# A change to a kernel

A Trainium2 kernel in raw Bass for eight cores. Each change is traced through the code before it is run; then its result is given, and at the end why.

## The kernel

This version passes the check below. Parts that the changes do not touch are left out, as marked.

~~~python
import contextlib
import itertools
import numpy as np
import ml_dtypes
import concourse.bass as bass
import concourse.mybir as mybir
from concourse.bass import IndirectOffsetOnAxis
from concourse.bass_utils import run_bass_kernel_spmd
F32 = mybir.dt.float32
BF16 = mybir.dt.bfloat16
F16 = mybir.dt.float16
I32 = mybir.dt.int32
U8 = mybir.dt.uint8
AF = mybir.ActivationFunctionType
ALU = mybir.AluOpType
AX = mybir.AxisListType.X
S, D, H, DK = 2048, 1024, 4, 256
NCH, NT, E, KTOP, FF = 16, 16, 8, 512, 2048
NPC = 48
EPS_L2, EPS_RMS, EPS_LN = 1e-6, 1e-5, 1e-5
class Sig:
    def __init__(self, sem, name, step, known):
        self.sem, self.name, self.step, self.n = sem, name, step, 0
        self.table, self.known = {}, known.get(name, {})
    def up(self, *key):
        self.n += self.step
        self.table[key] = self.n
        return self.step
    def at(self, *key):
        return self.known.get(key, 1)
class Arena:
    def __init__(self, ar, n):
        self.ar, self.n, self.placed = ar, n, []
    def alloc(self, name, elems, phases, dt=BF16):
        sz = ((elems if dt == BF16 else 2 * elems) + 1) // 2 * 2
        cands = sorted([(o, s) for (_, o, s, p) in self.placed if p & set(phases)])
        off = 0
        for (o, s) in cands:
            if off + sz <= o:
                break
            off = max(off, o + s)
        assert off + sz <= self.n, (name, off, sz, self.n)
        self.placed.append((name, off, sz, set(phases)))
        if dt == BF16:
            return self.ar[:, off:off + elems]
        return self.ar.bitcast(F32)[:, off // 2:off // 2 + elems]
class G:
    def __init__(self):
        self.d = {}
    def __getattr__(self, n):
        return self.d[n]
SIGS = [
    ("d_sm", 16), ("d_c1", 16), ("d_c2", 16), ("d_ws", 16), ("d_wo", 16), ("d_cw", 16), ("d_ga", 16),
    ("pe_G", 1), ("a_G", 1), ("v_G", 1), ("pe_GT", 1), ("v_GT", 1), ("v_GO", 1), ("v_halo", 1),
    ("pe_P", 1), ("v_P", 1), ("pe_C", 1), ("a_C", 1), ("a_sq", 1), ("pe_V", 1), ("a_V", 1),
    ("pe_ss", 1), ("v_ss", 1), ("p_ss", 1), ("pe_kt", 1), ("a_kt", 1), ("pe_gb", 1), ("a_gb", 1),
    ("v_zero", 1), ("p_d1", 1), ("v_mt", 1), ("pe_em", 1), ("a_em", 1), ("p_ehl", 1),
    ("pe_t", 1), ("a_t", 1), ("v_t", 1), ("pe_k", 1), ("v_r", 1), ("pe_u", 1), ("v_u", 1), ("pe_S", 1), ("a_S", 1),
# ... lines 59 to 69 stand in the diff
    g = G()
    g.d["nc"] = nc
    def dram(n, shp, kind="ExternalInput", dt=F32):
        g.d[n] = nc.dram_tensor(n, shp, dt, kind=kind).ap()
    dram("hs", [S, D])
    dram("hsT", [D, S])
    dram("wqT", [D, D])
    dram("wkT", [D, D])
    dram("wvT", [D, D])
    dram("wsT", [D, 128])
    dram("small", [128, 99])
    dram("woT", [D, D])
    dram("cwT", [D, E])
    dram("w1", [E, D, FF])
    dram("w2", [E, FF, D])
    dram("out", [S, D], "ExternalOutput")
    dram("x1s", [S, D], "Internal", BF16)
    dram("accd", [S, D], "Internal")
    dram("w216", [E, FF, D], "Internal", BF16)
    ii, jj = np.mgrid[0:128, 0:128]
    rtab = np.zeros((128, 16, 8, 4), dtype=ml_dtypes.bfloat16)
    rtab[..., 0] = np.arange(128)[:, None, None]
    rtab[..., 1] = np.arange(16)[None, :, None]
    sel = np.zeros((128, 4))
    for h in range(4):
        sel[32 * h, h] = sel[32 * h + 16, h] = 1.0
    def blob(items):
        parts, place, o = [], {}, 0
        for n, v, dt in items:
            w = np.ascontiguousarray(v).view(np.uint8).reshape(128, -1)
            w = np.pad(w, ((0, 0), (0, -w.shape[1] % 4))).view(np.float32)
            parts.append(w)
            place[n] = (o, v.shape[1], dt)
            o += w.shape[1]
        return np.ascontiguousarray(np.concatenate(parts, axis=1)), place
    bf = ml_dtypes.bfloat16
    c1, g.d["c1_place"] = blob([
        ("c_identf", np.eye(128, dtype=np.float32), F32),
        ("c_identb", np.eye(128, dtype=bf), BF16),
        ("c_sel", np.repeat(sel, 128, axis=1).astype(bf), BF16),
        ("c_lorow", np.where(np.arange(128) % 32 == 16, -1.0, 0.0)[:, None].astype(np.float32), F32),
        ("c_ones_b", np.ones((128, 1), dtype=bf), BF16),
        ("c_e127", (np.arange(128) == 127)[:, None].astype(np.float32), F32),
        ("c_mhalf", np.full((128, 8), -0.5, dtype=np.float32), F32),
        ("c_eps", np.tile(np.array([[EPS_L2, EPS_RMS, EPS_LN, 0.0]], dtype=np.float32), (128, 1)), F32),
        ("c_maskSL", (ii > jj).astype(np.float32), F32),
        ("c_maskIU", (ii <= jj).astype(np.float32), F32),
    ])
    c2, g.d["c2_place"] = blob([
        ("c_one2", np.ones((128, 128), dtype=bf), BF16),
        ("c_U", (ii < jj).astype(bf), BF16),
        ("c_B", (ii % 8 == jj % 8).astype(bf), BF16),
        ("c_L", ((ii % 8 == jj % 8) & (ii // 8 < jj // 8)).astype(bf), BF16),
        ("c_iota1", np.tile(np.arange(1, KTOP + 1, dtype=np.float16)[None, :], (128, 1)), F16),
        ("c_dig", np.tile(np.array([d << b for b in range(28, -1, -2) for d in range(4)], dtype=np.int32)[None, :],
                          (128, 1)), I32),
        ("c_R", rtab.reshape(128, 512), BF16),
    ])
    g.d["c1_dram"] = nc.inline_tensor(c1, "c1_d").ap()
    g.d["c2_dram"] = nc.inline_tensor(c2, "c2_d").ap()
    st = contextlib.ExitStack()
    sb = lambda n, shp, dt: st.enter_context(nc.sbuf_tensor(n, shp, dt))
    ps = lambda n, shp, dt: st.enter_context(nc.psum_tensor(n, shp, dt))
    ARN = 99936
    arT = sb("AR", [128, ARN], BF16)
    ar = Arena(arT, ARN)
    cols = lambda t, w, n: [t[:, w * i:w * (i + 1)] for i in range(n)]
    U, UP, P3, W4, M4 = {"u"}, {"u", "p3"}, {"p3"}, {"p3", "p4"}, {"p4"}
    g.d["hs_fm"] = cols(ar.alloc("hs_fm", 16384, U), 4096, 4)
    g.d["wt"] = cols(ar.alloc("wt", 12288, U), 2048, 6)
    g.d["dg"] = cols(ar.alloc("dg", 6144, U), 3072, 2)
    g.d["pre"] = ar.alloc("pre", 6 * 516, U)
    g.d["bnc"] = [ar.alloc(f"bnc{i}", 2048, U) for i in range(2)]
    g.d["ofm"] = ar.alloc("ofm", 16384, UP)
    late = g.ofm[:, 12288:16384]
    g.d["wsg"], g.d["ghi"] = late[:, 0:1024], late[:, 1024:1536]
    g.d["gfm"] = late[:, 1536:2560].bitcast(F32)
    for n, k, dt, c in (("kq", 2048, BF16, 3), ("vt", 1024, BF16, 3), ("sq", 2048, BF16, 1), ("ktm", 1024, BF16, 2),
                        ("at", 512, BF16, 2), ("mt", 1280, BF16, 2), ("cp", 512, BF16, 2), ("d1", 1280, BF16, 1),
                        ("gbs", 512, F32, 1), ("em", 256, F32, 1), ("emx", 256, F32, 2), ("ehl", 512, BF16, 1),
                        ("ttf", 512, BF16, 2), ("r", 256, BF16, 1), ("u", 256, BF16, 1), ("sS", 512, BF16, 2),
                        ("ob", 1024, BF16, 2), ("osq", 256, BF16, 1), ("dgo", 512, BF16, 1), ("ghl", 2048, BF16, 1),
                        ("pq", 1024, BF16, 2), ("tt", 512, BF16, 2), ("zero", 512, BF16, 1), ("wos", 8192, BF16, 1),
                        ("cws", 64, BF16, 1)):
        tiles = [ar.alloc(f"{n}{i}", k, UP, dt) for i in range(c)]
        g.d[n] = tiles if c > 1 else tiles[0]
    w1e = [ar.alloc(f"w1r{i}", 4096, W4) for i in range(4)]
    w2e = [ar.alloc(f"w2r{i}", 4096, W4) for i in range(3)]
    ar.alloc("pad", 24, W4)
    g.d["res"] = [ar.alloc(f"res{i}", D, P3, F32) for i in range(4)]
    g.d["x1b"] = [ar.alloc(f"x1b{i}", D, P3) for i in range(2)]
    g.d["x1fm"] = [ar.alloc(f"x1fm{i}", D, P3) for i in range(2)]
    g.d["P2"], g.d["ge"], g.d["crow"] = ar.alloc("P2", 128, W4, F32), ar.alloc("ge", 512, W4), ar.alloc("crow", 256, W4)
    g.d["w1r"] = w1e + [ar.alloc(f"w1r{i}", 4096, M4) for i in (4, 5)]
    g.d["w2r"] = w2e + [ar.alloc(f"w2r{i}", 4096, M4) for i in (3, 4, 5)]
    g.d["h_fm"] = cols(ar.alloc("h_fm", 8192, M4), 512, 16)
    g.d["xe"] = [ar.alloc(f"xe{i}", 4096, M4) for i in range(2)]
# ... lines 167 to 173 stand in the diff
        ("oss8", [128, 8], F32),
        ("orm", [128, 8], F32), ("lgs", [128, 128], F32),
        ("probs", [128, 128], F32), ("rx", [128, 48], F32), ("thr", [128, 4], I32),
# ... lines 177 to 183 stand in the diff
    for k in (1, 2):
        words = sum(-(-w * (4 if dt in (F32, I32) else 2) // 4) for _, w, dt in g.d[f"c{k}_place"].values())
        g.d[f"c{k}_s"] = sb(f"c{k}_s", [128, words], F32)
        for n, (o, w, dt) in g.d[f"c{k}_place"].items():
            m = 1 if dt in (F32, I32) else 2
            t = g.d[f"c{k}_s"] if dt == F32 else g.d[f"c{k}_s"].bitcast(dt)
            g.d[n] = t[:, m * o:m * o + w]
    g.d["gbias_s"], g.d["onc"], g.d["cwv"] = g.small_s[:, 0:1], g.small_s[:, 1:3], g.small_s[:, 3:99]
    for i, n in enumerate(("brk", "nrk", "nbr", "w1c")):
        g.d[n] = [g.cols8[:, 8 * i + 4 * u:8 * i + 4 * u + 4] for u in range(2)]
    g.d["oss"] = cols(g.oss8, 4, 2)
    g.d["lnst"] = cols(g.lnst4, 12, 4)
    g.d["lnmv"] = cols(g.lnmv4, 8, 4)
    g.d["gt"] = cols(g.gt4, 48, 4)
    g.d["go"] = cols(g.go4, 48, 4)
    g.d["PS"] = [ps(f"ps{i}", [128, 512], F32) for i in range(8)]
    g.d["PSb"] = [p.bitcast(BF16) for p in g.PS]
    g.d["rot"] = Rot((6, 7))
    nc.const_aps.register(F32, EPS_L2, g.c_eps[:, 0:1])
    nc.const_aps.register(F32, EPS_RMS, g.c_eps[:, 1:2])
    nc.const_aps.register(F32, EPS_LN, g.c_eps[:, 2:3])
    with st:
        for n, step in SIGS:
            g.d[n] = Sig(st.enter_context(nc.semaphore(n)), n, step, known)
        for n, k in SLOTS:
            g.d[n] = [Sig(st.enter_context(nc.semaphore(f"{n}{i}")), f"{n}{i}", 16, known) for i in range(k)]
        for n in HEADS:
            g.d[n] = [Sig(st.enter_context(nc.semaphore(f"{n}{i}")), f"{n}{i}", 1, known) for i in range(H)]
        with nc.Block() as blk:
            @blk.tensor
            def _(T):
                pe_program(g, T)
            @blk.vector
            def _(V):
                dve_program(g, V)
            @blk.scalar
            def _(A):
                act_program(g, A)
            @blk.gpsimd
            def _(P):
                pool_program(g, P)
            @blk.sync
            def _(Y):
                sp_program(g, Y)
    table = {n: g.d[n].table for n, _ in SIGS}
    for n, k in SLOTS + [(n, H) for n in HEADS]:
        table.update({f"{n}{i}": g.d[n][i].table for i in range(k)})
    return nc, table
def build():
    _, known = build_once({})
    nc, again = build_once(known)
    assert again == known
    return nc
KIND = (1, 1, 0, 0, 2, 2)
UNITS = [(h, b) for h in range(H) for b in range(4)]
NU = len(UNITS)
def spread(steps, lo, hi):
    return [(lo + (hi - lo) * (i + 0.5) / len(steps), x) for i, x in enumerate(steps)]
def a_steps(n):
    s = [("G", n), ("GT", n)] if n < 4 else []
    s += [("P", n, 0), ("P", n, 1), ("C", n, 0), ("P", n, 2), ("C", n, 1), ("P", n, 3), ("C", n, 2), ("P", n, 4),
          ("C", n, 3), ("P", n, 5), ("V", n, 0), ("V", n, 1)]
    return spread(s, 0.0, 1.0) + [(0.99, ("sq", n))]
# ... lines 247 to 252 left out
def w_steps(lo, hi):
    s = []
    for t in range(lo, hi):
        s += [(x, t - d) for d, x in enumerate(("W", "N", "X", "L")) if 0 <= t - d < NT]
    return spread(s, 0.0, 1.0)
def order():
    for s in range(-2, NU + 2):
# ... lines 260 to 268 left out
        if s >= NU - 2:
            t = 4 * (s - NU + 2)
            slot += w_steps(t, t + 4 if s < NU + 1 else NT + 3)
# ... lines 272 to 301 left out
    A.activation(out=g.gfm, in_=g.PS[g.rot.place["G", b]][:, 0:512], func=AF.Sigmoid,
                 bias=g.gbias_s[:, 0:1]).then_inc(g.a_G.sem, g.a_G.up(b))
def dve_G(g, V, b):
# ... lines 305 to 307 left out
    V.tensor_copy(out=g.ghi, in_=g.gfm).then_inc(g.v_G.sem, g.v_G.up(b, "hi"))
    V.wait_ge(g.v_G.sem, g.v_G.at(b, "hi"))
    V.scalar_tensor_tensor(out=g.ghl[:, 512 * b:512 * (b + 1)], in0=g.ghi, scalar=g.c_lorow[:, 0:1], in1=g.gfm,
                           op0=ALU.mult, op1=ALU.add).then_inc(g.v_G.sem, g.v_G.up(b))
# ... lines 312 to 319 left out
def dve_GT(g, V, b):
# ... lines 321 to 326 left out
    V.tensor_scalar(out=g.go[b], in0=g.gt[b], scalar1=-1.0, scalar2=1.0, op0=ALU.mult,
                    op1=ALU.add).then_inc(g.v_GO.sem, g.v_GO.up(b))
# ... lines 329 to 341 left out
def diag(g, X, h):
    if h >= 2:
        X.wait_ge(g.pe_V.sem, g.pe_V.at(4 * (h - 2) + 3, 1))
    for i in range(6):
        col = 12 * (2 * h + i % 2) + 4 * KIND[i]
        op = X.tensor_tensor(out=g.dg[h % 2][:, 512 * i:512 * (i + 1)].rearrange("p (j m) -> p j m", j=4),
                             in0=g.c_identb[:, :].rearrange("p (j m) -> p j m", j=1).to_broadcast([128, 4, 128]),
                             in1=g.cwv[:, col:col + 4].rearrange("p (j m) -> p j m", m=1).to_broadcast([128, 4, 128]),
                             op=ALU.mult)
# ... lines 351 to 366 left out
    V.tensor_copy(out=g.pre[:, 516 * i + 3:516 * i + 515],
                  in_=g.PS[g.rot.place["P", n, i]][:, 0:512]).then_inc(g.v_P.sem, g.v_P.up(n, i))
# ... lines 369 to 384 left out
    A.activation(out=out, in_=g.PS[g.rot.place["C", n, i]][:, 0:512].rearrange("p (c x) -> p c x", c=4),
                 func=AF.Silu).then_inc(g.a_C.sem, g.a_C.up(n, i))
# ... lines 387 to 411 left out
    A.activation(out=g.vt[n % 3][:, 512 * j:512 * (j + 1)], in_=g.PS[g.rot.place["V", n, j]][:, 0:512],
                 func=AF.Silu).then_inc(g.a_V.sem, g.a_V.up(n, j))
# ... lines 414 to 432 left out
def dve_ss(g, V, n):
# ... lines 434 to 436 left out
    V.tensor_scalar(out=g.ssb[:, :], in0=g.PS[g.rot.place["ss", n]][:, 0:8], scalar1=EPS_L2, scalar2=None,
                    op0=ALU.add).then_inc(g.v_ss.sem, g.v_ss.up(n))
def pool_ss(g, P, n):
# ... lines 440 to 448 left out
    P.tensor_tensor(out=g.rkq[:, :], in0=g.ssb[:, :], in1=g.c_mhalf[:, 0:8], op=ALU.pow).then_inc(g.p_ss.sem, g.p_ss.up(n, "r"))
    P.wait_ge(g.p_ss.sem, g.p_ss.at(n, "r"))
    P.tensor_tensor(out=g.brk[u], in0=col(g, "gt", n, 1), in1=g.rkq[:, 0:4], op=ALU.mult)
    P.tensor_scalar(out=g.nrk[u], in0=g.rkq[:, 0:4], scalar1=-1.0, scalar2=None,
                    op0=ALU.mult).then_inc(g.p_ss.sem, g.p_ss.up(n, "b"))
    P.wait_ge(g.p_ss.sem, g.p_ss.at(n, "b"))
    P.tensor_tensor(out=g.nbr[u], in0=g.brk[u], in1=g.nrk[u], op=ALU.mult)
    P.tensor_tensor(out=g.w1c[u], in0=col(g, "go", n, 2), in1=g.rkq[:, 4:8],
                    op=ALU.mult).then_inc(g.p_ss.sem, g.p_ss.up(n))
# ... lines 458 to 468 left out
    A.activation(out=g.ktm[n % 2], in_=g.PSb[g.rot.place["kt", n]][:, 0:1024],
                 func=AF.Copy).then_inc(g.a_kt.sem, g.a_kt.up(n))
# ... lines 471 to 480 left out
    A.activation(out=g.gbs, in_=g.PS[g.rot.place["gb", n]][:, 0:512], func=AF.Copy).then_inc(g.a_gb.sem, g.a_gb.up(n))
MT = (0, 512, 896, 1152, 1280)
def pool_d1(g, P, n):
# ... lines 484 to 488 left out
    for c in range(4):
        op = P.tensor_tensor(out=g.d1[:, MT[c]:MT[c] + 128], in0=g.c_identb[:, :],
                             in1=col(g, "go", n, 0)[:, c:c + 1].to_broadcast([128, 128]), op=ALU.mult)
    op.then_inc(g.p_d1.sem, g.p_d1.up(n))
def dve_mt(g, V, n, c):
# ... lines 494 to 498 left out
    if c < 4:
        w = 512 - 128 * c
        op = V.tensor_tensor_scan(out=g.mt[n % 2][:, MT[c]:MT[c] + w], data0=g.gbs[:, 128 * c:512],
                                  data1=g.d1[:, MT[c]:MT[c] + w], initial=0.0, op0=ALU.mult, op1=ALU.add)
    else:
        op = V.tensor_tensor_scan(out=g.cp[n % 2][96:128, 0:512], data0=g.gbs[96:128, 0:512],
                                  data1=g.zero[96:128, 0:512], initial=g.c_e127[96:128, 0:1], op0=ALU.mult, op1=ALU.add)
# ... lines 506 to 554 left out
def dve_t(g, V, n, k):
    if k == 0:
# ... lines 557 to 561 left out
        for s in range(2):
            pb = g.PS[2 + s]
            V.wait_ge(g.pe_t.sem, g.pe_t.at(n, 0, s))
            for i in range(2):
                c = 2 * s + i
                V.scalar_tensor_tensor(out=g.pq[0][:, 256 * c:256 * c + 128], in0=pb[:, 256 * i:256 * i + 128],
                                       scalar=g.nbr[n % 2][:, c:c + 1], in1=g.c_maskSL[:, :], op0=ALU.mult, op1=ALU.mult)
            op = V.tensor_tensor(out=each(g.at[n % 2][:, 256 * s:256 * (s + 1)]),
                                 in0=each(pb[:, 0:512], 256)[:, :, 128:256],
                                 in1=g.c_maskIU[:, :].rearrange("p (j m) -> p j m", j=1).to_broadcast([128, 2, 128]),
                                 op=ALU.mult)
        op.then_inc(g.v_t.sem, g.v_t.up(n, 0))
    elif k == 1:
        V.wait_ge(g.pe_t.sem, g.pe_t.at(n, 1))
        q = each(g.pq[0], 256)[:, :, 128:256]
        V.tensor_copy(out=q, in_=each(g.PSb[4][:, 0:512])).then_inc(g.v_t.sem, g.v_t.up(n, 1, "q"))
        V.tensor_tensor(out=each(g.tt[0]), in0=each(g.PSb[4][:, 0:512]),
                        in1=g.c_identb[:, :].rearrange("p (j m) -> p j m", j=1).to_broadcast([128, 4, 128]),
                        op=ALU.add).then_inc(g.v_t.sem, g.v_t.up(n, 1))
    elif 3 <= k <= 7:
        V.wait_ge(g.pe_t.sem, g.pe_t.at(n, k, "t"))
        V.wait_ge(g.v_t.sem, g.v_t.at(n, k - 1 if k > 3 else 1))
        V.tensor_tensor(out=g.tt[k % 2], in0=g.tt[(k - 1) % 2], in1=g.PS[4][:, 0:512],
                        op=ALU.add).then_inc(g.v_t.sem, g.v_t.up(n, k))
def act_t(g, A, n, k):
# ... lines 587 to 595 left out
    elif k == 8:
# ... lines 597 to 600 left out
        for c in range(4):
            op = A.activation(out=g.ttf[n % 2][:, 128 * c:128 * (c + 1)], in_=g.PS[4][:, 128 * c:128 * (c + 1)],
                              func=AF.Copy, scale=g.brk[n % 2][:, c:c + 1])
# ... lines 604 to 625 left out
def act_em(g, A, n, c):
# ... lines 627 to 630 left out
    op = A.activation(out=g.emx[c % 2], in_=ps[:, 0:256], func=AF.Copy, scale=col(g, "gt", n, 2)[:, c:c + 1])
# ... lines 632 to 639 left out
    P.tensor_copy(out=g.ehl[:, 0:256], in_=g.em).then_inc(g.p_ehl.sem, g.p_ehl.up(n, "hi"))
    P.wait_ge(g.p_ehl.sem, g.p_ehl.at(n, "hi"))
    P.tensor_tensor(out=g.ehl[:, 256:512], in0=g.em, in1=g.ehl[:, 0:256],
                    op=ALU.subtract).then_inc(g.p_ehl.sem, g.p_ehl.up(n))
# ... lines 644 to 653 left out
def dve_k(g, V, n, c):
# ... lines 655 to 661 left out
        V.tensor_copy(out=g.r, in_=v).then_inc(g.v_r.sem, g.v_r.up(n, c))
        return
    V.wait_ge(g.pe_k.sem, g.pe_k.at(n, c))
    V.scalar_tensor_tensor(out=g.r, in0=g.PS[1][:, 0:256], scalar=g.nrk[n % 2][:, c:c + 1], in1=v, op0=ALU.mult,
                           op1=ALU.add).then_inc(g.v_r.sem, g.v_r.up(n, c))
# ... lines 667 to 678 left out
    V.tensor_copy(out=g.u, in_=g.PS[1][:, 0:256]).then_inc(g.v_u.sem, g.v_u.up(n, c))
# ... lines 680 to 703 left out
    A.activation(out=g.sS[(m + 1) % 2], in_=g.PS[0][:, 0:512], func=AF.Copy).then_inc(g.a_S.sem, g.a_S.up(m))
def dve_o(g, V, n, c):
# ... lines 706 to 709 left out
    V.scalar_tensor_tensor(out=g.ob[n % 2][:, 256 * c:256 * (c + 1)], in0=g.PS[5][:, 0:256],
                           scalar=g.w1c[n % 2][:, c:c + 1], in1=g.emx[c % 2], op0=ALU.mult,
                           op1=ALU.add).then_inc(g.v_o.sem, g.v_o.up(n, c))
# ... lines 713 to 718 left out
    A.activation(out=g.osq, in_=g.ob[n % 2][:, 256 * c:256 * (c + 1)], func=AF.Square,
                 accum_out=g.oss[n % 2][:, c:c + 1]).then_inc(g.a_sum.sem, g.a_sum.up(n, c))
def pool_rms(g, P, n):
# ... lines 722 to 724 left out
    P.tensor_scalar(out=g.orm[:, 0:4], in0=g.oss[n % 2][:, 0:4], scalar1=1.0 / DK, scalar2=EPS_RMS, op0=ALU.mult,
                    op1=ALU.add).then_inc(g.p_rms.sem, g.p_rms.up(n, 0))
    P.wait_ge(g.p_rms.sem, g.p_rms.at(n, 0))
    P.tensor_tensor(out=g.orm[:, 4:8], in0=g.orm[:, 0:4], in1=g.c_mhalf[:, 0:4],
                    op=ALU.pow).then_inc(g.p_rms.sem, g.p_rms.up(n, 1))
    P.wait_ge(g.p_rms.sem, g.p_rms.at(n, 1))
    P.tensor_tensor(out=each(g.dgo), in0=g.c_identb[:, :].rearrange("p (j m) -> p j m", j=1).to_broadcast([128, 4, 128]),
                    in1=g.orm[:, 4:8].rearrange("p (j m) -> p j m", m=1).to_broadcast([128, 4, 128]),
                    op=ALU.mult).then_inc(g.p_rms.sem, g.p_rms.up(n))
# ... lines 734 to 745 left out
    A.activation(out=g.ofm.rearrange("p (f t) -> p f t", f=8)[:, 2 * h + ct, 512 * b:512 * (b + 1)],
                 in_=g.PS[g.rot.place["ot", n, ct]][:, 0:512], func=AF.Copy).then_inc(g.a_ot.sem, g.a_ot.up(n, ct))
# ... lines 748 to 760 left out
def dve_norm(g, V, ph, t, src):
    st, mv = g.lnst[t % 4], g.lnmv[t % 4]
    for i in range(2):
        op = V.bn_stats(out=st[:, 6 * i:6 * (i + 1)], in_=src[:, 512 * i:512 * (i + 1)])
    op.then_inc(g.v_bn.sem, g.v_bn.up(ph, t))
    V.wait_ge(g.v_bn.sem, g.v_bn.at(ph, t))
    V.bn_aggr(out=mv[:, 0:2], in_=st[:, 0:12]).then_inc(g.v_mv.sem, g.v_mv.up(ph, t))
def dve_shift(g, V, ph, t):
    mv = g.lnmv[t % 4]
    V.scalar_tensor_tensor(out=mv[:, 4:5], in0=mv[:, 0:1], scalar=-1.0, in1=mv[:, 3:4], op0=ALU.mult,
                           op1=ALU.mult).then_inc(g.v_rs.sem, g.v_rs.up(ph, t))
def dve_W(g, V, t):
    r, d = g.res[t % 4], g.d_res[t % 4]
    V.wait_ge(d.sem, d.at(t))
    for nh in range(2):
        V.wait_ge(g.pe_wo.sem, g.pe_wo.at(t, nh))
        V.tensor_tensor(out=r[:, 512 * nh:512 * (nh + 1)], in0=r[:, 512 * nh:512 * (nh + 1)],
                        in1=g.PS[g.rot.place["W", t, nh]][:, 0:512], op=ALU.add).then_inc(g.v_res.sem, g.v_res.up(t, nh))
    V.wait_ge(g.v_res.sem, g.v_res.at(t, 1))
    dve_norm(g, V, "x1", t, r)
def pool_W(g, P, t):
    mv = g.lnmv[t % 4]
    P.wait_ge(g.v_mv.sem, g.v_mv.at("x1", t))
    P.tensor_scalar(out=mv[:, 2:3], in0=mv[:, 1:2], scalar1=EPS_LN, scalar2=None,
                    op0=ALU.add).then_inc(g.p_ln.sem, g.p_ln.up(t, 0))
    P.wait_ge(g.p_ln.sem, g.p_ln.at(t, 0))
    P.tensor_tensor(out=mv[:, 3:4], in0=mv[:, 2:3], in1=g.c_mhalf[:, 0:1],
                    op=ALU.pow).then_inc(g.p_ln.sem, g.p_ln.up(t))
# ... lines 789 to 797 left out
def act_N(g, A, t):
    mv = g.lnmv[t % 4]
# ... lines 800 to 804 left out
    A.activation(out=g.x1b[t % 2], in_=g.res[t % 4], func=AF.Identity, scale=mv[:, 3:4],
                 bias=mv[:, 4:5]).then_inc(g.a_x1b.sem, g.a_x1b.up(t))
    A.wait_ge(g.a_x1b.sem, g.a_x1b.at(t))
    A.activation(out=g.res[t % 4], in_=g.res[t % 4], func=AF.Identity, scale=mv[:, 3:4],
# ... lines 809 to 813 left out
    A.activation(out=g.x1fm[t % 2], in_=g.PSb[g.rot.place["X", t]][:, 0:1024],
                 func=AF.Copy).then_inc(g.a_xf.sem, g.a_xf.up(t))
# ... lines 816 to 824 left out
    V.tensor_copy(out=g.lgs[:, 8 * t:8 * (t + 1)], in_=g.PS[g.rot.place["L", t]][:, 0:8]).then_inc(g.v_lg.sem, g.v_lg.up(t))
def sp_res(g, Y, t):
    if t < NT:
        if t >= 4:
            d = g.d_x1f[t % 4]
            Y.wait_ge(d.sem, d.at(t - 4))
        d = g.d_res[t % 4]
        Y.dma_start(out=g.res[t % 4], in_=g.hs[128 * t:128 * (t + 1), :]).then_inc(d.sem, d.up(t))
def sp_out(g, Y):
    Y.wait_ge(g.pe_V.sem, g.pe_V.at(NU - 1, 1))
    for i in range(2):
        Y.wait_ge(g.d_bs[i].sem, g.d_bs[i].at(NPC - 2 + i))
    for t in range(3):
        sp_res(g, Y, t)
    for t in range(NT):
        sp_res(g, Y, t + 3)
        Y.wait_ge(g.a_x1b.sem, g.a_x1b.at(t))
        d = g.d_x1b[t % 2]
        Y.dma_start(out=g.x1s[128 * t:128 * (t + 1), :], in_=g.x1b[t % 2]).then_inc(d.sem, d.up(t))
        Y.wait_ge(g.a_x1f.sem, g.a_x1f.at(t))
        d = g.d_x1f[t % 4]
        Y.dma_start(out=g.accd[128 * t:128 * (t + 1), :], in_=g.res[t % 4]).then_inc(d.sem, d.up(t))
def pe_route(g, T):
# ... lines 848 to 851 left out
    T.transpose(g.PS[0][:, 0:128], g.probs[:, :], g.c_identf[:, :]).then_inc(g.pe_r.sem, g.pe_r.up("p2"))
    for r in range(15):
        T.wait_ge(g.v_r2.sem, g.v_r2.at("count", r))
        T.matmul(g.PS[1][:, 0:4], g.c_B[:, :], g.cnt4[:, 0:4], start=True,
                 stop=True).then_inc(g.pe_r.sem, g.pe_r.up("sum", r))
# ... lines 857 to 859 left out
    mm.then_inc(g.pe_r.sem, g.pe_r.up("mt"))
# ... lines 861 to 867 left out
    mm.then_inc(g.pe_r.sem, g.pe_r.up("pos"))
def pe_list(g, T, e, t):
    if t == 0:
        T.wait_ge(g.v_r2.sem, g.v_r2.at("p") if e == 0 else g.v_r2.at("ls", e - 1))
        T.wait_ge(g.v_r2.sem, g.v_r2.at("R"))
    T.wait_ge(g.v_oh.sem, g.v_oh.at(e, t))
    for j in range(4):
        mm = T.matmul(g.PS[7][:, 4 * j:4 * (j + 1)], g.oh[t % 8][:, 128 * j:128 * (j + 1)],
                      g.c_R[:, 4 * (8 * t + e):4 * (8 * t + e) + 4], start=(t == 0 and j == 0), stop=(t == 15),
                      skip_group_check=True)
    mm.then_inc(g.pe_ls.sem, g.pe_ls.up(e, t))
def dve_route(g, V):
    lg = g.lgs[:, :].rearrange("p (t e) -> p t e", e=8)
    pr = g.probs[:, :].rearrange("p (t e) -> p t e", e=8)
    V.wait_ge(g.d_c2.sem, g.d_c2.at())
    V.wait_ge(g.v_lg.sem, g.v_lg.at(NT - 1))
    V.tensor_reduce(out=g.rx[:, 0:16], in_=lg, axis=AX, op=ALU.max).then_inc(g.v_r2.sem, g.v_r2.up("max"))
    V.wait_ge(g.v_r2.sem, g.v_r2.at("max"))
    V.tensor_tensor(out=pr, in0=lg, in1=g.rx[:, 0:16].rearrange("p (t e) -> p t e", e=1).to_broadcast([128, 16, 8]),
                    op=ALU.subtract).then_inc(g.v_r2.sem, g.v_r2.up("sub"))
    V.memset(g.cand[:, :], 0.0).then_inc(g.v_r2.sem, g.v_r2.up("cand", -1))
    V.memset(g.cnt4[:, 0:1], 128.0)
    V.wait_ge(g.a_exp.sem, g.a_exp.at())
    V.tensor_reduce(out=g.rx[:, 16:32], in_=pr, axis=AX, op=ALU.add).then_inc(g.v_r2.sem, g.v_r2.up("sm"))
    V.wait_ge(g.v_r2.sem, g.v_r2.at("sm"))
    V.reciprocal(out=g.rx[:, 32:48], in_=g.rx[:, 16:32]).then_inc(g.v_r2.sem, g.v_r2.up("rc"))
    V.wait_ge(g.v_r2.sem, g.v_r2.at("rc"))
    V.tensor_tensor(out=pr, in0=pr, in1=g.rx[:, 32:48].rearrange("p (t e) -> p t e", e=1).to_broadcast([128, 16, 8]),
                    op=ALU.mult).then_inc(g.v_r2.sem, g.v_r2.up("p"))
    V.wait_ge(g.pe_r.sem, g.pe_r.at("p2"))
    V.tensor_copy(out=g.P2[:, :], in_=g.PS[0][:, 0:128]).then_inc(g.v_r2.sem, g.v_r2.up("P2"))
    V.wait_ge(g.v_r2.sem, g.v_r2.at("P2"))
    thf = g.thr[:, :].bitcast(F32)
    for r in range(15):
        V.wait_ge(g.v_r2.sem, g.v_r2.at("cand", r - 1))
        V.tensor_scalar(out=g.thr[:, :], in0=g.c_dig[:, 4 * r:4 * r + 4], scalar1=g.cand[:, :].bitcast(I32), scalar2=None,
                        op0=ALU.bitwise_or).then_inc(g.v_r2.sem, g.v_r2.up("thr", r))
        V.wait_ge(g.v_r2.sem, g.v_r2.at("thr", r))
        for j in range(1, 4):
            op = V.tensor_scalar(out=g.ge[:, 128 * j:128 * (j + 1)], in0=g.P2[:, :], scalar1=thf[:, j:j + 1], scalar2=0.0,
                                 op0=ALU.is_ge, op1=ALU.add, accum_out=g.cnt4[:, j:j + 1])
        op.then_inc(g.v_r2.sem, g.v_r2.up("count", r))
        V.wait_ge(g.pe_r.sem, g.pe_r.at("sum", r))
        V.scalar_tensor_tensor(out=g.sel[:, :], in0=g.PS[1][:, 0:4], scalar=float(KTOP), in1=thf, op0=ALU.is_ge,
                               op1=ALU.mult).then_inc(g.v_r2.sem, g.v_r2.up("sel", r))
        V.wait_ge(g.v_r2.sem, g.v_r2.at("sel", r))
        V.tensor_reduce(out=g.cand[:, :], in_=g.sel[:, :], axis=AX,
                        op=ALU.max).then_inc(g.v_r2.sem, g.v_r2.up("cand", r))
    V.wait_ge(g.v_r2.sem, g.v_r2.at("cand", 14))
    for i, op in ((0, ALU.is_gt), (1, ALU.is_equal)):
        ins = V.tensor_scalar(out=g.mk2[:, 128 * i:128 * (i + 1)], in0=g.P2[:, :], scalar1=g.cand[:, 0:1], scalar2=0.0,
                              op0=op, op1=ALU.add, accum_out=g.mcnt[:, i:i + 1])
    ins.then_inc(g.v_r2.sem, g.v_r2.up("mask"))
    V.wait_ge(g.v_r2.sem, g.v_r2.at("mask"))
    for i in range(2):
        op = V.tensor_scalar(out=g.crow[:, 128 * i:128 * (i + 1)], in0=g.c_one2[:, :], scalar1=g.mcnt[:, i:i + 1],
                             scalar2=None, op0=ALU.mult)
    op.then_inc(g.v_r2.sem, g.v_r2.up("crow"))
    V.wait_ge(g.pe_r.sem, g.pe_r.at("mt"))
    V.tensor_copy(out=g.mtk[:, :], in_=g.PSb[6][:, 0:256]).then_inc(g.v_r2.sem, g.v_r2.up("mt"))
    R4 = g.c_R[:, :].rearrange("p (c k) -> p c k", k=4)
    hi, lo = R4[:, :, 2:3], R4[:, :, 3:4]
    p3 = g.probs[:, :].rearrange("p (c k) -> p c k", k=1)
    V.tensor_copy(out=hi, in_=p3).then_inc(g.v_r2.sem, g.v_r2.up("hi"))
    V.wait_ge(g.v_r2.sem, g.v_r2.at("hi"))
    V.tensor_tensor(out=lo, in0=p3, in1=hi, op=ALU.subtract).then_inc(g.v_r2.sem, g.v_r2.up("R"))
    V.wait_ge(g.pe_r.sem, g.pe_r.at("pos"))
    V.wait_ge(g.v_r2.sem, g.v_r2.at("mt"))
    for i in range(2):
        op = V.scalar_tensor_tensor(out=g.posm[:, 128 * i:128 * (i + 1)], in0=g.PS[2 + i][:, 0:128], scalar=1.0,
                                    in1=g.mtk[:, 128 * i:128 * (i + 1)], op0=ALU.add, op1=ALU.mult)
    op.then_inc(g.v_r2.sem, g.v_r2.up("pos2"))
    V.wait_ge(g.v_r2.sem, g.v_r2.at("pos2"))
# ... lines 941 to 946 stand in the diff
    elif e > 0:
        V.wait_ge(g.pe_ls.sem, g.pe_ls.at(e - 1, t + 8))
    V.tensor_scalar(out=g.oh[t % 8], in0=g.c_iota1[:, :], scalar1=g.posm[:, 8 * t + e:8 * t + e + 1], scalar2=None,
                    op0=ALU.is_equal).then_inc(g.v_oh.sem, g.v_oh.up(e, t))
def dve_list(g, V, e):
    V.wait_ge(g.pe_ls.sem, g.pe_ls.at(e, 15))
    if e > 0:
        V.wait_ge(g.v_ix.sem, g.v_ix.at(e - 1))
    V.tensor_copy(out=g.lsb[:, :], in_=g.PS[7][:, 0:16]).then_inc(g.v_r2.sem, g.v_r2.up("ls", e))
    V.wait_ge(g.v_r2.sem, g.v_r2.at("ls", e))
    V.tensor_tensor(out=g.gcol[:, 4 * e:4 * e + 4], in0=g.lsb[:, 2:16:4], in1=g.lsb[:, 3:16:4], op=ALU.add)
    V.scalar_tensor_tensor(out=g.idxc[:, 4 * e:4 * e + 4], in0=g.lsb[:, 1:16:4], scalar=128.0, in1=g.lsb[:, 0:16:4],
                           op0=ALU.mult, op1=ALU.add).then_inc(g.v_ix.sem, g.v_ix.up(e))
def pe_gx(g, T, e, i):
    if i == 0:
        T.wait_ge(g.d_ga.sem, g.d_ga.at(e))
    if i > 0 or e > 0:
        T.wait_ge(g.a_gx.sem, g.a_gx.at(e, i - 1) if i > 0 else g.a_gx.at(e - 1, 3))
    for r in range(2):
        for c in range(4):
            mm = T.transpose(g.PSb[6][:, 512 * r + 128 * c:512 * r + 128 * (c + 1)],
                             g.gtm[:, D * c + 128 * (2 * i + r):D * c + 128 * (2 * i + r + 1)], g.c_identb[:, :])
    mm.then_inc(g.pe_gx.sem, g.pe_gx.up(e, i))
def evac_step(k):
    e, n = divmod(k - 6, 24)
    return ("a", e, n) if n < 16 else ("v", e, n - 16)
def pe_bank(g, T, k):
    if k >= 6:
        who, e, n = evac_step(k)
        if who == "a":
            T.wait_ge(g.a_f1.sem, g.a_f1.at(e, n))
        else:
            T.wait_ge(g.v_f2.sem, g.v_f2.at(e, n))
    return g.PS[k % 6]
def pe_moe(g, T):
    T.wait_ge(g.v_r2.sem, g.v_r2.at("pos"))
    for t in range(NT):
        pe_list(g, T, 0, t)
    for i in range(4):
        pe_gx(g, T, 0, i)
    for t in range(NT):
        pe_list(g, T, 1, t)
    for e in range(E):
        xe = g.xe[e % 2]
        for m in range(16):
            ps = pe_bank(g, T, 24 * e + m)
            if m == 0:
                T.wait_ge(g.a_gx.sem, g.a_gx.at(e, 3))
            Q = 4 * e + m // 4
            if m % 4 == 0:
                T.wait_ge(g.d_w1[Q % 6].sem, g.d_w1[Q % 6].at(Q))
            w1 = g.w1r[Q % 6].rearrange("p (kk q) -> p kk q", kk=8)
            for kk in range(8):
                mm = T.matmul(ps[:, 0:512], w1[:, kk, 128 * (m % 4):128 * (m % 4 + 1)],
                              xe[:, KTOP * kk:KTOP * (kk + 1)], start=(kk == 0), stop=(kk == 7))
            mm.then_inc(g.pe_f1.sem, g.pe_f1.up(e, m))
            if e + 2 < E:
                pe_list(g, T, e + 2, m)
        for tm in range(4):
            pss = [pe_bank(g, T, 24 * e + 16 + 2 * tm + nh) for nh in range(2)]
            for kk in range(16):
                Q = 4 * e + kk // 4
                if tm == 0:
                    T.wait_ge(g.a_f1.sem, g.a_f1.at(e, kk))
                    if kk % 4 == 0:
                        T.wait_ge(w2_sig(g, Q).sem, w2_sig(g, Q).at(Q))
                w2 = g.w2r[Q % 6].rearrange("p (kk q) -> p kk q", kk=4)
                for nh in range(2):
                    mm = T.matmul(pss[nh][:, 0:512], g.h_fm[kk][:, 128 * tm:128 * (tm + 1)],
                                  w2[:, kk % 4, 512 * nh:512 * (nh + 1)], start=(kk == 0), stop=(kk == 15))
            mm.then_inc(g.pe_f2.sem, g.pe_f2.up(e, tm))
            if e + 1 < E:
                pe_gx(g, T, e + 1, tm)
def dve_moe(g, V):
    for e in range(2):
        for t in range(NT):
            dve_onehot(g, V, e, t)
        dve_list(g, V, e)
    for e in range(E):
        if e + 2 < E:
# ... lines 1027 to 1032 stand in the diff
                V.wait_ge(g.d_sc[tm].sem, g.d_sc[tm].at(e - 1))
            for nh in range(2):
                V.tensor_scalar(out=g.ysc[tm][:, 512 * nh:512 * (nh + 1)],
                                in0=g.PS[(24 * e + 16 + 2 * tm + nh) % 6][:, 0:512],
                                scalar1=g.gcol[:, 4 * e + tm:4 * e + tm + 1], scalar2=None,
                                op0=ALU.mult).then_inc(g.v_f2.sem, g.v_f2.up(e, 2 * tm + nh))
def act_gx(g, A, e, i):
    A.wait_ge(g.pe_gx.sem, g.pe_gx.at(e, i))
    if i == 0 and e >= 2:
        A.wait_ge(g.pe_f1.sem, g.pe_f1.at(e - 2, 15))
    A.activation(out=g.xe[e % 2][:, 1024 * i:1024 * (i + 1)], in_=g.PSb[6][:, :],
                 func=AF.Copy).then_inc(g.a_gx.sem, g.a_gx.up(e, i))
def act_moe(g, A):
    A.wait_ge(g.v_r2.sem, g.v_r2.at("sub"))
    A.activation(out=g.probs[:, :], in_=g.probs[:, :], func=AF.Exp).then_inc(g.a_exp.sem, g.a_exp.up())
    for i in range(4):
        act_gx(g, A, 0, i)
    for e in range(E):
        for m in range(16):
            A.wait_ge(g.pe_f1.sem, g.pe_f1.at(e, m))
            if m == 0 and e > 0:
                A.wait_ge(g.pe_f2.sem, g.pe_f2.at(e - 1, 3))
            A.activation(out=g.h_fm[m], in_=g.PS[(24 * e + m) % 6][:, 0:512],
                         func=AF.Silu).then_inc(g.a_f1.sem, g.a_f1.up(e, m))
        for i in range(4):
            if e + 1 < E:
                act_gx(g, A, e + 1, i)
def pool_gather(g, P, e):
    P.wait_ge(g.v_ix.sem, g.v_ix.at(e))
    if e > 0:
        P.wait_ge(g.pe_gx.sem, g.pe_gx.at(e - 1, 3))
    for c in range(4):
        P.indirect_dma_start(out=g.gtm[:, D * c:D * (c + 1)], out_offset=None, in_=g.x1s[:, :],
                             in_offset=IndirectOffsetOnAxis(g.idxc[:, 4 * e + c:4 * e + c + 1], 0)
                             ).then_inc(g.d_ga.sem, g.d_ga.up(e))
def pool_early(g, P, n, c):
    if n == NU - 2:
        if c == 0:
            P.wait_ge(g.pe_V.sem, g.pe_V.at(NU - 1, 1))
            for i in range(2):
                P.wait_ge(g.d_bs[i].sem, g.d_bs[i].at(NPC - 2 + i))
        load_w1(g, P, c)
    elif n == NU - 1 and c < 3:
        load_w2(g, P, c, g.w2)
def pool_moe(g, P):
    P.wait_ge(g.v_lg.sem, g.v_lg.at(NT - 1))
    P.wait_ge(g.a_x1f.sem, g.a_x1f.at(NT - 1))
    for i in range(2):
        P.wait_ge(g.d_x1b[i].sem, g.d_x1b[i].at(NT - 2 + i))
    for i in range(4):
        P.wait_ge(g.d_x1f[i].sem, g.d_x1f[i].at(NT - 4 + i))
    load_w2(g, P, 3, g.w2)
    load_w1(g, P, 4)
    load_w1(g, P, 5)
    pool_gather(g, P, 0)
    pool_gather(g, P, 1)
    for e in range(E):
        for Q in range(4 * e + 6, 4 * e + 10):
            load_w1(g, P, Q)
        for tm in range(4):
            P.wait_ge(g.v_f2.sem, g.v_f2.at(e, 2 * tm + 1))
            if tm == 0 and e > 0:
                for j in range(4):
                    P.wait_ge(g.d_sc[j].sem, g.d_sc[j].at(e - 1))
            P.indirect_dma_start(out=g.accd[:, :],
                                 out_offset=IndirectOffsetOnAxis(g.idxc[:, 4 * e + tm:4 * e + tm + 1], 0),
                                 in_=g.ysc[tm], in_offset=None,
                                 compute_op=ALU.add).then_inc(g.d_sc[tm].sem, g.d_sc[tm].up(e))
        if e + 2 < E:
            pool_gather(g, P, e + 2)
        if e == 5:
            for Q in range(28, 30):
                load_w2(g, P, Q, g.w2)
        if e == 6:
            for Q in range(30, 32):
                load_w2(g, P, Q, g.w2)
def load_w1(g, P, Q):
    e, q = divmod(Q, 4)
    if e >= E:
        return
    if Q >= 6:
        P.wait_ge(g.pe_f1.sem, g.pe_f1.at((Q - 6) // 4, 4 * ((Q - 6) % 4) + 3))
    d = g.d_w1[Q % 6]
    P.dma_start(out=g.w1r[Q % 6].rearrange("p (kk q) -> p kk q", kk=8),
                in_=g.w1[e][:, 512 * q:512 * (q + 1)].rearrange("(kk p) q -> p kk q", p=128)
                ).then_inc(d.sem, d.up(Q))
def w2_sig(g, Q):
    return (g.d_w2 if 4 <= Q < 28 else g.d_w2c)[Q % 6]
def load_w2(g, X, Q, src):
    e, q = divmod(Q, 4)
    if Q >= 6:
        X.wait_ge(g.pe_f2.sem, g.pe_f2.at((Q - 6) // 4, 3))
    d = w2_sig(g, Q)
    X.dma_start(out=g.w2r[Q % 6].rearrange("p (kk q) -> p kk q", kk=4),
                in_=src[e][512 * q:512 * (q + 1), :].rearrange("(kk p) q -> p kk q", p=128)
                ).then_inc(d.sem, d.up(Q))
def sp_moe(g, Y):
    for i in range(2):
        Y.wait_ge(g.d_bs[i].sem, g.d_bs[i].at(NPC - 2 + i))
    Y.wait_ge(g.v_lg.sem, g.v_lg.at(NT - 1))
    for i in range(2):
        Y.wait_ge(g.d_x1b[i].sem, g.d_x1b[i].at(NT - 2 + i))
    for i in range(4):
# ... lines 1136 to 1141 stand in the diff
    V.reciprocal(out=mv[:, 3:4], in_=mv[:, 2:3]).then_inc(g.v_rc.sem, g.v_rc.up(t))
    V.wait_ge(g.v_rc.sem, g.v_rc.at(t))
    dve_shift(g, V, "out", t)
# ... lines 1145 to 1152 stand in the diff
    for t in range(NT + 1):
        if t < NT:
            A.wait_ge(g.v_mv.sem, g.v_mv.at("out", t))
            A.activation(out=g.lnmv[t % 4][:, 2:3], in_=g.lnmv[t % 4][:, 1:2], func=AF.Sqrt,
                         bias=EPS_LN).then_inc(g.a_std.sem, g.a_std.up(t))
# ... lines 1158 to 1180 stand in the diff
            pe_G(g, T, x[1])
        elif x[0] == "GT":
            pe_GT(g, T, x[1])
        elif x[0] == "P":
            pe_P(g, T, x[1], x[2])
        elif x[0] == "C":
            pe_C(g, T, x[1], x[2])
        elif x[0] == "V":
            pe_V(g, T, x[1], x[2])
        elif x[0] == "ss":
            pe_ss(g, T, x[1])
        elif x[0] == "kt":
            pe_kt(g, T, x[1])
        elif x[0] == "gb":
            pe_gb(g, T, x[1])
        elif x[0] == "ot":
            pe_ot(g, T, x[1], x[2])
        elif x[0] == "em":
            pe_em(g, T, x[1], x[2])
        elif x[0] == "t":
            pe_t(g, T, x[1], x[2])
            if x[1:] == (NU - 1, 8):
                g.rot.more([(2, g.a_t, (NU - 1, 7, 0)), (3, g.a_t, (NU - 1, 7, 1)), (4, g.a_t, (NU - 1, 8))])
        elif x[0] == "k":
            pe_k(g, T, x[1], x[2])
        elif x[0] == "u":
            pe_u(g, T, x[1], x[2])
        elif x[0] == "o":
            pe_o(g, T, x[1], x[2])
        elif x[0] == "W":
            pe_W(g, T, x[1])
        elif x[0] == "X":
            pe_X(g, T, x[1])
        elif x[0] == "L":
            pe_L(g, T, x[1])
    pe_route(g, T)
    pe_moe(g, T)
def dve_wo(g, V, f):
    if f == 0:
        V.wait_ge(g.d_wo.sem, g.d_wo.at())
    V.tensor_scalar(out=g.wos[:, 1024 * f:1024 * (f + 1)], in0=g.wos[:, 1024 * f:1024 * (f + 1)],
                    scalar1=g.onc[:, f % 2:f % 2 + 1], scalar2=None, op0=ALU.mult).then_inc(g.v_wo.sem, g.v_wo.up(f))
def dve_program(g, V):
    V.memset(g.zero, 0.0)
    V.memset(g.d1, 0.0).then_inc(g.v_zero.sem, g.v_zero.up())
    V.wait_ge(g.v_zero.sem, g.v_zero.at())
    V.wait_ge(g.d_sm.sem, g.d_sm.at())
    V.wait_ge(g.d_c1.sem, g.d_c1.at())
    for h in range(2):
        diag(g, V, h)
    for x in order():
        if x[0] == "G":
            dve_G(g, V, x[1])
        elif x[0] == "GT":
            dve_GT(g, V, x[1])
        elif x[0] == "P":
            dve_P(g, V, x[1], x[2])
        elif x[0] == "ss":
            dve_ss(g, V, x[1])
        elif x[0] == "mt":
            dve_mt(g, V, x[1], x[2])
            if x[2] == 4 and 5 <= x[1] < 13:
                dve_wo(g, V, x[1] - 5)
# ... lines 1244 to 1298 left out
        P.dma_start(out=g.wt[i].rearrange("p (kk m) -> p kk m", kk=8),
                    in_=(g.wqT, g.wkT, g.wvT)[k][:, 256 * h:256 * (h + 1)].rearrange("(kk p) m -> p kk m", p=128)
                    ).then_inc(g.d_w[i].sem, g.d_w[i].up(h))
def pool_hs(g, P, b):
    P.dma_start(out=g.hs_fm[b].rearrange("p (kk t) -> p kk t", kk=8),
                in_=g.hsT[:, 512 * b:512 * (b + 1)].rearrange("(kk p) t -> p kk t", p=128)
                ).then_inc(g.d_hs[b].sem, g.d_hs[b].up())
# ... lines 1306 to 1311 left out
    P.dma_start(out=g.bnc[x % 2], in_=chunk_of(g.w2, x)).then_inc(g.d_bl[x % 2].sem, g.d_bl[x % 2].up(x))
def pool_wo(g, P):
    P.dma_start(out=g.wos.rearrange("p (kk m) -> p kk m", kk=8),
                in_=g.woT.rearrange("(kk p) m -> p kk m", p=128)).then_inc(g.d_wo.sem, g.d_wo.up())
    P.dma_start(out=g.cws.rearrange("p (kk m) -> p kk m", kk=8),
                in_=g.cwT.rearrange("(kk p) m -> p kk m", p=128)).then_inc(g.d_cw.sem, g.d_cw.up())
def pool_program(g, P):
    P.dma_start(out=g.wsg.rearrange("p (kk m) -> p kk m", kk=8),
                in_=g.wsT.rearrange("(kk p) m -> p kk m", p=128)).then_inc(g.d_ws.sem, g.d_ws.up())
# ... lines 1321 to 1351 left out
    pool_final(g, P)
def sp_program(g, Y):
    Y.dma_start(out=g.small_s[:, :], in_=g.small[:, :]).then_inc(g.d_sm.sem, g.d_sm.up())
    Y.dma_start(out=g.c1_s[:, :], in_=g.c1_dram[:, :]).then_inc(g.d_c1.sem, g.d_c1.up())
    Y.dma_start(out=g.c2_s[:, :], in_=g.c2_dram[:, :]).then_inc(g.d_c2.sem, g.d_c2.up())
    for x in range(NPC):
        Y.wait_ge(g.d_bl[x % 2].sem, g.d_bl[x % 2].at(x))
        Y.dma_start(out=chunk_of(g.w216, x), in_=g.bnc[x % 2]).then_inc(g.d_bs[x % 2].sem, g.d_bs[x % 2].up(x))
    sp_out(g, Y)
    sp_moe(g, Y)
    sp_final(g, Y)
def host_in_map(inputs, core):
    f32 = np.float32
    hs = np.ascontiguousarray(np.asarray(inputs["L0_attn_hidden_states"], f32)[core])
    ws = np.zeros((128, D), f32)
# ... lines 1367 to 1397 left out
~~~

## The check

Each version is built for the chip and then run in the instruction-level simulator with its race detector on. The run must end, and the outputs must be finite and agree with the reference within bounds. A version can fail by a data race, a semaphore race, a deadlock, NaN or inf, wrong values, a read of memory that it has not written, or a refusal by the build. The simulator fills memory that was never written with NaN and refuses most reads of bytes that still belong to an earlier tile.

## Change 1, to the kernel above

~~~diff
--- before.py
+++ after.py
@@ -59,11 +59,11 @@
     ("pe_o", 1), ("v_o", 1), ("a_sum", 1), ("p_rms", 1), ("pe_ot", 1), ("a_ot", 1), ("v_wo", 1),
     ("pe_wo", 1), ("v_res", 1), ("v_bn", 1), ("v_mv", 1), ("p_ln", 1), ("a_std", 1), ("v_rc", 1), ("v_rs", 1),
     ("a_x1b", 1), ("a_x1f", 1), ("pe_xp", 1), ("a_xf", 1), ("pe_lg", 1), ("v_lg", 1), ("a_exp", 1), ("v_r2", 1),
-    ("pe_r", 1), ("v_oh", 1), ("pe_ls", 1), ("v_ix", 1),
+    ("pe_r", 1), ("d_out", 16), ("v_il", 1), ("v_oh", 1), ("pe_ls", 1), ("v_ix", 1),
     ("pe_gx", 1), ("a_gx", 1), ("pe_f1", 1), ("a_f1", 1), ("pe_f2", 1), ("v_f2", 1), ("a_fin", 1),
 ]
 SLOTS = [("d_hs", 4), ("d_w", 6), ("d_bl", 2), ("d_bs", 2), ("d_res", 4), ("d_x1b", 2), ("d_x1f", 4), ("d_w1", 6),
-         ("d_w2", 6), ("d_w2c", 6), ("d_sc", 4), ("d_fl", 8), ("d_out", 8)]
+         ("d_w2", 6), ("d_w2c", 6), ("d_sc", 4), ("d_fl", 2), ("d_fg", 8)]
 HEADS = ["x_dg"]
 def build_once(known):
     nc = bass.Bass("TRN2", target_bir_lowering=False)
@@ -167,7 +167,9 @@
     g.d["gtm"] = ar.alloc("gtm", 4096, M4)
     g.d["oh"] = [ar.alloc(f"oh{i}", KTOP, M4) for i in range(8)]
     g.d["ysc"] = [ar.alloc(f"ysc{i}", D, M4, F32) for i in range(4)]
-    g.d["fin"] = [ar.alloc(f"fin{i}", D, {"p5"}, F32) for i in range(8)]
+    own = [ar.alloc(f"fin{i}", D, M4, F32) for i in range(8)]
+    lent = [g.d[n][i].bitcast(F32)[:, D * j:D * (j + 1)] for n in ("w1r", "w2r") for i in (2, 3) for j in range(2)]
+    g.d["fin"] = own + lent
     for n, shp, dt in (
         ("small_s", [128, 99], F32), ("gt4", [128, 192], F32), ("go4", [128, 192], F32),
         ("ssb", [128, 8], F32), ("rkq", [128, 8], F32), ("cols8", [128, 32], F32),
@@ -177,7 +179,7 @@
         ("cand", [128, 1], F32), ("cnt4", [128, 4], BF16), ("sel", [128, 4], F32),
         ("mk2", [128, 256], BF16), ("mcnt", [128, 2], F32), ("mtk", [128, 256], BF16),
         ("posm", [128, 256], F32), ("lsb", [128, 16], F32),
-        ("idxc", [128, 4 * E], I32), ("gcol", [128, 4 * E], F32),
+        ("idxc", [128, 4 * E], I32), ("idxl", [128, 48], F32), ("idxg", [128, 16], I32), ("gcol", [128, 4 * E], F32),
         ("lnst4", [128, 48], F32), ("lnmv4", [128, 32], F32),
     ):
         g.d[n] = sb(n, shp, dt)
@@ -941,6 +943,15 @@
     V.tensor_tensor(out=g.posm[:, 0:128], in0=g.posm[:, 0:128], in1=g.posm[:, 128:256],
                     op=ALU.add).then_inc(g.v_r2.sem, g.v_r2.up("pos"))
     V.wait_ge(g.v_r2.sem, g.v_r2.at("pos"))
+def dve_last(g, V):
+    tok = g.c_R[:, :].rearrange("p (t x) -> p t x", x=32)
+    out = [g.idxl[:, 16 * i:16 * (i + 1)].rearrange("p (t x) -> p t x", x=1) for i in range(3)]
+    V.scalar_tensor_tensor(out=out[0], in0=tok[:, :, 29:30], scalar=128.0, in1=tok[:, :, 28:29], op0=ALU.mult, op1=ALU.add)
+    V.tensor_scalar(out=out[1], in0=g.posm[:, 0:128].rearrange("p (t e) -> p t e", e=8)[:, :, 7:8], scalar1=0.0,
+                    scalar2=65536.0, op0=ALU.is_equal, op1=ALU.mult).then_inc(g.v_il.sem, g.v_il.up("a"))
+    V.wait_ge(g.v_il.sem, g.v_il.at("a"))
+    V.tensor_tensor(out=g.idxg[:, :].rearrange("p (t x) -> p t x", x=1), in0=out[0], in1=out[1],
+                    op=ALU.add).then_inc(g.v_il.sem, g.v_il.up())
 def dve_onehot(g, V, e, t):
     if t >= 8:
         V.wait_ge(g.pe_ls.sem, g.pe_ls.at(e, t - 8))
@@ -1027,6 +1038,8 @@
             for t in range(NT):
                 dve_onehot(g, V, e + 2, t)
             dve_list(g, V, e + 2)
+        if e == 0:
+            dve_last(g, V)
         for tm in range(4):
             V.wait_ge(g.pe_f2.sem, g.pe_f2.at(e, tm))
             if e > 0:
@@ -1136,6 +1149,32 @@
         Y.wait_ge(g.d_x1f[i].sem, g.d_x1f[i].at(NT - 4 + i))
     for Q in range(4, 28):
         load_w2(g, Y, Q, g.w216)
+def sp_final(g, Y):
+    for j in range(4):
+        Y.wait_ge(g.d_sc[j].sem, g.d_sc[j].at(E - 2))
+    for t in range(NT):
+        if t == 8:
+            Y.wait_ge(g.pe_f1.sem, g.pe_f1.at(E - 2, 15))
+            Y.wait_ge(g.pe_f2.sem, g.pe_f2.at(E - 2, 3))
+        d = g.d_fl[t // 8]
+        Y.dma_start(out=g.fin[t], in_=g.accd[128 * t:128 * (t + 1), :]).then_inc(d.sem, d.up(t))
+    for t in range(NT):
+        Y.wait_ge(g.a_fin.sem, g.a_fin.at(t))
+        Y.dma_start(out=g.out[128 * t:128 * (t + 1), :], in_=g.fin[t]).then_inc(g.d_out.sem, g.d_out.up(t))
+    Y.wait_ge(g.d_out.sem, g.d_out.at(NT - 1))
+def pool_final(g, P):
+    P.wait_ge(g.v_il.sem, g.v_il.at())
+    for j in range(4):
+        P.wait_ge(g.d_sc[j].sem, g.d_sc[j].at(E - 1))
+    for t in range(NT):
+        if t % 8 == 0:
+            P.wait_ge(g.d_fl[t // 8].sem, g.d_fl[t // 8].at(t + 7))
+        d = g.d_fg[t % 8]
+        if t >= 8:
+            P.wait_ge(d.sem, d.at(t - 8))
+        P.indirect_dma_start(out=g.fin[t], out_offset=None, in_=g.accd[:, :],
+                             in_offset=IndirectOffsetOnAxis(g.idxg[:, t:t + 1], 0), bounds_check=S - 1,
+                             oob_is_err=False).then_inc(d.sem, d.up(t))
 def dve_scale(g, V, t):
     mv = g.lnmv[t % 4]
     V.wait_ge(g.a_std.sem, g.a_std.at(t))
@@ -1145,8 +1184,8 @@
 def dve_final(g, V):
     for t in range(NT + 1):
         if t < NT:
-            V.wait_ge(g.d_fl[t % 8].sem, g.d_fl[t % 8].at(t))
-            dve_norm(g, V, "out", t, g.fin[t % 8])
+            V.wait_ge(g.d_fg[t % 8].sem, g.d_fg[t % 8].at(t))
+            dve_norm(g, V, "out", t, g.fin[t])
         if t >= 1:
             dve_scale(g, V, t - 1)
 def act_final(g, A):
@@ -1158,23 +1197,8 @@
         if t >= 1:
             u = t - 1
             A.wait_ge(g.v_rs.sem, g.v_rs.at("out", u))
-            A.activation(out=g.fin[u % 8], in_=g.fin[u % 8], func=AF.Identity, scale=g.lnmv[u % 4][:, 3:4],
+            A.activation(out=g.fin[u], in_=g.fin[u], func=AF.Identity, scale=g.lnmv[u % 4][:, 3:4],
                          bias=g.lnmv[u % 4][:, 4:5]).then_inc(g.a_fin.sem, g.a_fin.up(u))
-def pool_final(g, P):
-    for t in range(NT):
-        d = g.d_out[t % 8]
-        P.wait_ge(g.a_fin.sem, g.a_fin.at(t))
-        P.dma_start(out=g.out[128 * t:128 * (t + 1), :], in_=g.fin[t % 8]).then_inc(d.sem, d.up(t))
-    for t in range(NT - 8, NT):
-        P.wait_ge(g.d_out[t % 8].sem, g.d_out[t % 8].at(t))
-def sp_final(g, Y):
-    for j in range(4):
-        Y.wait_ge(g.d_sc[j].sem, g.d_sc[j].at(E - 1))
-    for t in range(NT):
-        d = g.d_fl[t % 8]
-        if t >= 8:
-            Y.wait_ge(g.d_out[t % 8].sem, g.d_out[t % 8].at(t - 8))
-        Y.dma_start(out=g.fin[t % 8], in_=g.accd[128 * t:128 * (t + 1), :]).then_inc(d.sem, d.up(t))
 def pe_program(g, T):
     for x in order():
         if x[0] == "G":
~~~

### Trace

1. Hunks in diff order.
- SIGS gains `d_out` (one semaphore, step 16) and `v_il`. SLOTS changes `d_fl` from 8 to 2, drops the eight `d_out` and adds `d_fg` × 8.
- `fin` becomes 8 own tiles in phase M4 plus 8 tiles lent from `w1r[2..3]` and `w2r[2..3]`.
- New SBUF tensors are `idxl` [128,48] F32 and `idxg` [128,16] I32.
- `dve_last` builds `idxg` and is called in `dve_moe` at e == 0.
- New `sp_final` loads `accd` into all 16 `fin` tiles after `d_sc` at E-2, then stores to `out`.
- New `pool_final` re-gathers rows from `accd` after `d_sc` at E-1.
- `dve_final` and `act_final` use `d_fg` and `fin[t]`. The old `pool_final` and `sp_final` go.

2. Semaphore values. `d_fl[0]` collects t = 0..7, reaching 128 at key 7, and `d_fl[1]` reaches 128 at key 15. Pool waits `at(t + 7)` at t = 0 and t = 8, the full total in both cases, so no partial count is used. `d_out` sums to 256 and only `at(NT - 1)` = 256 is waited. `d_fg[t % 8]` takes t and t+8, and `P.wait_ge(d.sem, d.at(t - 8))` precedes the second. `v_il` has key ("a",) = 1 and key () = 2, and Pool waits for 2. Could expert 7's scatter help `d_sc` reach its E-2 value of 112? Pool itself waits for all four at e-1 before the first scatter of e = 7, so no.

3. Arena space, since the limit is close. U tiles end at 42008, `ofm` at 58392, and the other UP tiles add 41536, ending at 99928. W4 and P3 tiles fill 0..42008 exactly (`crow` ends there). M4: `w1r4`, `w1r5` and `w2r3` fill 28696..40984. Then `w2r4` and `w2r5` end at 50200, `h_fm` 58392, `xe` 66584, `gtm` 70680, `oh` 74776, `ysc` 82968. Eight `fin` tiles of 2048 elements end at 99352, below 99936, so the assert holds.

4. Whole SBUF in bytes. AR is 199872, c1 2876, c2 3312, and the small tensors before the change sum to 6144, giving 212204. The new ones add 192 + 64, so 212460. The Trainium skill's SBUF page gives about 208 KiB usable, 212992. About 500 bytes remain before rounding of small tensors, so it fits, with little spare.

5. Own `fin` tiles at 82968..99352 cover former `ob`, `ghl`, `pq`, `tt`, `zero` and `wos`. Could those still be in use? The SP load waits for expert 6's scatters, which follow `v_f2`, `pe_f2` and `a_f1`, long after the W/L stage that `v_lg` ends. That reuse is ordered. No other M4 tile shares the range.

6. Lent tiles. Each 4096-element BF16 slot bitcasts to 2048 F32, two pieces of D = 1024. `gfm` already takes a bitcast from a slice, so the form is in use. Slots 2 and 3 by Q % 6: Q = 26 and 27 (expert 6) are last, and Q = 28..31 take slots 4, 5, 0, 1. Q = 32 and 33 return at `if e >= E`. The t == 8 waits are `pe_f1.at(6, 15)` and `pe_f2.at(6, 3)`, which follow the last reads of both rings. These writes are safe.

7. `dve_last` indices. `c_R` column 4(8t+e)+k with e = 7 gives columns 28 (partition) and 29 (t) of each 32. So `out[0]` = 128t + p: t = 0 gives p, t = 7 gives 896 + p, t = 15 gives 1920 + p. Those `c_R` columns come from the c2 load awaited in `dve_route`; only columns 2 and 3 were rewritten. `posm[:, 8t+7]` is zero exactly for unselected tokens, since `posm` is (pos+1)·mask, and then 65536 is added. The sum stays below 2^24, so it is exact. The `v_il` "a" wait separates the adds. `out[2]` is an unused view, never read. Operands are SBUF tensors of matching [128,16,1] shape.

8. Gather. Selected rows have an index at most 2047 and overwrite `fin[t]` row p with the final `accd` row. Others are out of bounds and `oob_is_err=False` leaves the loaded row. Every row is written by the SP load first, which the `d_fl` wait establishes, so no unwritten byte is exposed. DVE reads after `d_fg`, ACT after `v_rs`, and the store after `a_fin`. Numerically the end result is complete on any schedule.

9. Does the early load share DRAM bytes with a write? SP reads `accd[128 * t:128 * (t + 1), :]` for t = 0, 7, 15 after only `d_sc` at 112, plus the expert-6 PE waits. The Pool scatter for e = 7 writes `accd` with `compute_op=ALU.add` after `v_f2.at(7, 2*tm+1)` and `d_sc` at 6. Does that scatter wait for the loads? Its waits name only `v_f2` and `d_sc`; `d_fl` is first waited inside `pool_final`, after all scatters are issued. Does SP wait for the scatter? No: the E-1 wait stood in the removed `sp_final` and now stands only on Pool. Expert 7 selects 512 distinct tokens, and the loads cover all 2048 rows, so 512 rows are both read and accumulated with no edge between them.

10. Could timing or queue order supply the edge? The loads are on SP and the scatter on Pool. The DMA page of the Trainium skill says nothing orders DMAs across engines except a completion semaphore. The later gather repairs the values but does not order the accesses. The four scatters of one expert, also mutually unwaited, touch distinct rows, so they do not show that a read of the same rows is tolerated. Whether the detector looks at an indirect destination by rows, as a whole tensor or not at all is not on the printed lines.

11. No deadlock appears: SP's loads need only expert 6, Pool's gathers need those loads and its own scatters, and DVE, ACT and SP's stores follow.

12. Weighing: space, indices, counts and reuse of the weight slots close. The remaining fault is the read of `accd` unordered with expert 7's accumulating write, present on every schedule as a missing edge though harmless to the values. The forecast is a data race report; the main doubt is how an indirect DRAM write is tracked.

Verdict before the run: it fails with a data race (chance of passing: 39 in 100).

### Result

The version failed with a data race.

~~~text
RaceCondition: Single-core race (core 0)
WRITE(accd) without proper synchronization with prior op READ(accd) that updates d_fl0 to 16, but this WRITE only waited on d_fl0 >= 0. Both are SDMA packets (numbered per (queue, engine) ring, over the whole run, in the order their producers registered them): prior is packets on HWDGE queue of SP (qSPDynamicHW) engines 0,1,2,3,4,5,6,7,8,9,10,11,12,13,14,15 (#123 on engine 0); current is packet #167 on SWDGE queue 0 (qPoolDynamic) engine 0: different DMA queues, and nothing but a waited semaphore orders packets across queues. Remedy: wait the earlier DMA's semaphore before issuing the later on [cut]
Prior Instruction I-15824 :  SP DMACopy out=[dt.float32@AR_set+41484:[[49968, 128], [1, 1024]]] in=[dt.float32@accd_set:[[1024, 128], [1, 1024]]] queue=qSPDynamicHW mode=Copy oob_is_err=True cce_op=AluOpType.bypass single_packet=False ant_dge_precooked=True  update:S[d_fl0]+=16
Current Instruction I-15496 :  PL DMACopy out=[dt.float32@accd_set:[[1024, 2048], [1, 1024]]] in=[dt.float32@AR_set+37388:[[49968, 128], [1, 1024]], dt.int32@idxc_set+28:[[32, 128], [1, 1]], R[Pool_last_index]] queue=qPoolDynamic mode=Copy oob_is_err=True cce_op=AluOpType.add single_packet=False ant_dge_precooked=False  update:S[d_sc0]+=16
~~~

## Trying a fix

Step 9 found this: `AR_set+41484` is `fin[0]`, the first `d_fl0` load, and `idxc_set+28` is expert 7's first scatter, `update:S[d_sc0]`. The remedy is cut. Pool must wait for both `d_fl` totals before that scatter; delaying SP's loads would undo the change.

~~~diff
--- before.py
+++ after.py
@@ -1108,4 +1108,7 @@
                 for j in range(4):
                     P.wait_ge(g.d_sc[j].sem, g.d_sc[j].at(e - 1))
+            if tm == 0 and e == E - 1:
+                for i in range(2):
+                    P.wait_ge(g.d_fl[i].sem, g.d_fl[i].at(8 * i + 7))
             P.indirect_dma_start(out=g.accd[:, :],
                                  out_offset=IndirectOffsetOnAxis(g.idxc[:, 4 * e + tm:4 * e + tm + 1], 0),
~~~

Both waits ask for 128, the whole total of each `d_fl` semaphore, so all sixteen reads of `accd` precede all four expert 7 scatters. SP's loads need only expert 6's scatters and matmuls, and the last weight loads are issued earlier on Pool, so no cycle forms. No space is added. The remaining risk is a hidden fault in the bounded gather or the lent tiles, neither of which the first run is known to have judged. Chance of passing: 85 in 100.

The patched version passed the check.

The pass confirms that the missing edge was the fault. The patched lines, not run on a chip, cure it: all sixteen loads finish before expert 7's first scatter, which may touch any row of `accd`. The early load stays; its overlap with expert 7's scatters is given up. The `d_fl` waits left in `pool_final` are now redundant and could go. With this order the bounded gather and lent tiles passed too.

## Why change 1 failed

By the Trainium skill's DMA page, only a waited completion semaphore orders DMAs on different queues. Before the change, `sp_final` waited for `d_sc` at `E - 1` ahead of every load.

By the code, a chip's values would survive even unpatched: `pool_final` re-gathers the rows that expert 7 accumulates into, after its scatters and the loads, and that scatter writes no others. No chip run shows it.

The trace in hindsight. Step 9 decided it and holds, and step 10 rightly refused queue order as an edge.

Two steps are inexact. Step 6's "the last reads of both rings" holds only for slots 2 and 3, the lent ones, since expert 7 still reads slots 4, 5, 0 and 1 of each ring. Step 5's list leaves out `osq`, `dgo` and the upper half of `sS[1]`, which lie in the same range and are covered by the same ordering. The recount gives the same end of 99352 for the `fin` tiles, 212460 bytes in all, and the same semaphore totals.

Step 10 left open how the detector tracks an indirect destination. The failing run settles that it does check it: the message reports the scatter's `WRITE(accd)` against the prior `READ(accd)`. That run also got as far as the simulator, which agrees with the space sums of steps 3 and 4, and the patched version's pass bears out step 11's finding of no deadlock, now with the added waits.

To carry over. When a change lets a DMA read a buffer that a later DMA on another queue may still write, check that the write is issued only after a wait, direct or through other semaphores, that the read's completion must satisfy. A later gather that repairs the values does not order the two accesses.
